# A change to a kernel

A Trainium2 kernel in raw Bass. Each change is traced through the code before it is run; then its result is given, and at the end why.

## The inputs

From the reference program:

~~~python
kernel_name = 'mk_xattn_ffn_d1_seqx_r8_ae4e09'
~~~

The reference program's inputs, by name, type and shape:

~~~text
x: float32 [8, 128, 128]
ctx_1024: float32 [8, 128, 128]
L0_xattn_wq: float32 [128, 128]
L0_xattn_bq: float32 [128]
L0_xattn_wk: float32 [128, 128]
L0_xattn_bk: float32 [128]
L0_xattn_wv: float32 [128, 128]
L0_xattn_bv: float32 [128]
L0_xattn_wo: float32 [128, 128]
L0_xattn_bo: float32 [128]
L0_ffn_norm_scale: float32 [128]
L0_ffn_gate_w: float32 [32, 128]
L0_ffn_gate_b: float32 [32]
L0_ffn_w1: float32 [32, 256, 128]
L0_ffn_b1: float32 [32, 256]
L0_ffn_w2: float32 [32, 128, 128]
L0_ffn_b2: float32 [32, 128]
~~~

## The kernel

This version passes the check below. Parts that the changes do not touch are left out, as marked.

~~~python
from contextlib import ExitStack
import numpy as np
import concourse.bass as bass
from concourse import mybir
F32 = mybir.dt.float32
BF16 = mybir.dt.bfloat16
I32 = mybir.dt.int32
U32 = mybir.dt.uint32
ALU = mybir.AluOpType
ACT = mybir.ActivationFunctionType
AX = mybir.AxisListType
P = 128
B = 8
D = 128
H = 16
DK = D // H
G = 4
HP = H // 2
E = 32
K = 4
FF = 128
TOK = B * P
C = 64
UNITS = 64
# ... lines 25 to 30 left out
PE_ROWS = (1, 3, 5, 7)
U = 4
ROW = D + 4
LIMIT = 7.0
ROUND = 3.0 * 2.0 ** 22
ALPHA = 1.702
EPS = 1e-5
# ... lines 38 to 46 stand in the diff
    c[:, C_TRI:C_TRI + P] = p[:, None] < p[None, :]
    c[:, C_IOTA:C_IOTA + E] = np.arange(E)
    c[:, C_BASE:C_BASE + E] = TOK * np.arange(E)
    b, k = np.meshgrid(np.arange(B), np.arange(K), indexing="ij")
    c[:, C_CODE:C_CODE + B * K] = (b * P * K + k).reshape(-1)[None, :] + K * p[:, None]
    c[:, C_P] = p
    c[:, C_DUMMY:C_DUMMY + TILES] = K * TOK + C * E + P * np.arange(TILES)[None, :] + p[:, None]
# ... lines 54 to 69 stand in the diff
    def sem(name):
        return ctx.enter_context(nc.semaphore(name))
    with ctx:
        routed = nc.dram_tensor("routed", (E * TOK, ROW), F32, kind="Internal").ap()
        returned = nc.dram_tensor("returned", (K * TOK + C * E + TILES * P, D), F32, kind="Internal").ap()
        x_sb = sb("x_sb", [P, B, D])
        xbo = sb("xbo", [P, B, D])
        cT_all = sb("cT_all", [P, B, P])
        yT_all = sb("yT_all", [P, B, P])
        wq_sb = sb("wq_sb", [P, D])
        wkv_sb = sb("wkv_sb", [P, 2 * D])
        wo_sb = sb("wo_sb", [P, D])
        bo_sb = sb("bo_sb", [P, D])
        sc_sb = sb("sc_sb", [P, D])
        gate_sb = sb("gate_sb", [P, E])
        gb_sb = sb("gb_sb", [P, E])
        g_sb = sb("g_sb", [P, E])
        cst = sb("cst", [P, C_END])
# ... lines 88 to 90 left out
        b_res = sb("b_res", [3 * E, 2, 2 * FF + D])
        b_part = sb("b_part", [3 * E, 3, 2 * FF + D], BF16)
# ... lines 93 to 101 stand in the diff
        st1 = sb("st1", [P, B, 6])
        mv1 = sb("mv1", [P, B, 2])
        ve1 = sb("ve1", [P, B])
        rs1 = sb("rs1", [P, B])
        half_neg = sb("half_neg", [P, B])
        y_all = sb("y_all", [P, B, D])
        kT_sb = sb("kT_sb", [P, B, P])
        qm = sb("qm", [P, B, GH, P])
# ... lines 110 to 117 stand in the diff
        on = sb("on", [P, D])
        onT = sb("onT", [P, P])
        x2 = sb("x2", [P, B, D])
        st2 = sb("st2", [P, 6])
        mv2 = sb("mv2", [P, 2])
        ve2 = sb("ve2", [P, 1])
        rs2 = sb("rs2", [P, 1])
# ... lines 125 to 127 left out
        ve3 = sb("ve3", [P, B])
        rs3 = sb("rs3", [P, B])
# ... lines 130 to 140 stand in the diff
        w_all = sb("w_all", [P, B, K])
# ... lines 142 to 150 stand in the diff
        nt = sb("nt", [UNITS, E])
        ones_e = sb("ones_e", [UNITS, E])
        incl = sb("incl", [UNITS, E])
        excl = sb("excl", [UNITS, E])
        past = sb("past", [UNITS, E])
# ... lines 156 to 176 left out
        dest_all = sb("dest_all", [P, TILES], U32)
        fin = w12_sb[:, :, :].rearrange("p e c -> p (e c)")[:, 0:B * K * D].rearrange("p (b k d) -> p b k d", b=B, k=K)
        acc = y_all
        y_slots = [pT[:, i // 2, 1, 2 * (i % 2):2 * (i % 2) + 2, :] for i in range(U)]
# ... lines 181 to 195 stand in the diff
        v_mm = sem("v_mm")
        qa_done = sem("qa_done")
# ... lines 198 to 203 stand in the diff
        wqkv_ld = sem("wqkv_ld")
        ln_ld = sem("ln_ld")
# ... lines 206 to 209 left out
        const_set = sem("const_set")
        pool_set = sem("pool_set")
# ... lines 212 to 217 left out
        xbo_done = sem("xbo_done")
# ... lines 219 to 224 left out
        v_done = sem("v_done")
# ... lines 226 to 232 left out
        o_mm = sem("o_mm")
        rden_done = sem("rden_done")
        on_done = sem("on_done")
        onT_mm = sem("onT_mm")
        onT_done = sem("onT_done")
        wo_mm = sem("wo_mm")
        x2_done = sem("x2_done")
        st2_done = sem("st2_done")
        mv2_done = sem("mv2_done")
        ve2_done = sem("ve2_done")
        rs2_done = sem("rs2_done")
        tmp_done = sem("tmp_done")
        code_set = sem("code_set")
        tT_mm = sem("tT_mm")
        tT_done = sem("tT_done")
        gate_mm = sem("gate_mm")
# ... lines 249 to 260 stand in the diff
        mv3_done = sem("mv3_done")
        ve3_done = sem("ve3_done")
# ... lines 263 to 265 left out
        wsub_done = sem("wsub_done")
        ew_done = sem("ew_done")
# ... lines 268 to 274 stand in the diff
        plan_mm = sem("plan_mm")
        tab_done = sem("tab_done")
# ... lines 277 to 311 left out
        def load_kept(engine, b):
            src = returned[0:K * TOK, :].rearrange("(b p k) d -> b p k d", k=K, p=P)
# ... lines 314 to 317 left out
        def weighted_sum(engine, bs):
            engine.wait_ge(w_done, 1)
            engine.wait_ge(xr_done, B)
            for k in range(K):
                for b in bs:
# ... lines 323 to 326 left out
                    engine.scalar_tensor_tensor(out=acc[:, b, :], in0=fin[:, b, k, :], scalar=w_all[:, b, k:k + 1],
                                                in1=acc[:, b, :] if k else xr[:, b, :],
                                                op0=ALU.mult, op1=ALU.add).then_inc(acc_done[b], 1)
        @block.sync
        def _(sp):
            x_rows = x.rearrange("(b p) d -> p b d", p=P)
            ctx_rows = ctxT.rearrange("i (b t) -> i b t", b=B)
            sp.dma_start(x_sb[:, 0:4, :], x_rows[:, 0:4]).then_inc(x_ld[0], 16)
            sp.dma_start(x_sb[:, 4:8, :], x_rows[:, 4:8]).then_inc(x_ld[1], 16)
            sp.dma_start(cst[:, :], consts).then_inc(cst_ld, 16)
# ... lines 337 to 343 stand in the diff
            sp.dma_start(b_sb[:, :], b12).then_inc(bias_ld, 16)
            sp.dma_start(routed.rearrange("(e r) c -> r e c", e=E)[0:C], blank).then_inc(filled, 16)
            sp.wait_ge(c_ld[1], 16)
            sp.wait_ge(yT_done, 2)
            for j in range(B):
                e0, e1 = j * E // B, (j + 1) * E // B
# ... lines 350 to 357 stand in the diff
                    if d == 0:
                        sp.wait_ge(tab_done, 3)
                    row_d = table(sp, mybir.EngineType.SP, 1, FIRST + 4 * d, 4, E * TOK - C)
# ... lines 361 to 365 left out
                if q >= U:
                    sp.wait_ge(xa_ld[q % U], 32 * (q // U))
                for h in range(2):
                    sp.dma_start(xt[0:C, 2 * q + h, :], routed[bass.ds(row_q[h], C), :]).then_inc(xa_ld[q % U], 16)
                if q % 2 == 1 and q < SINGLES - 1:
                    load_starts(sp, (q + 1) // 2)
                if d >= 0:
                    if d >= 2:
                        sp.wait_ge(xb_ld[d % 2], 32 * (d // 2))
                    for h in range(2):
                        sp.dma_start(xt[C:P, 2 * q + h, :], routed[bass.ds(row_d[2 + h], C), :]).then_inc(xb_ld[d % 2], 16)
            for i in range(U):
                sp.wait_ge(back[i], 32 * (PAIRS // U))
            for b in (0, 2, 4, 6):
                load_kept(sp, b)
            for b in (0, 2, 4, 6):
                store_out(sp, b)
            sp.wait_ge(out_st, 16 * B)
        @block.gpsimd
        def _(pool):
            pool.memset(half_neg[:, :], -0.5).then_inc(pool_set, 1)
# ... lines 387 to 393 stand in the diff
                pool.wait_ge(ve1_done, h + 1)
                pool.tensor_tensor(rs1[:, 4 * h:4 * h + 4], ve1[:, 4 * h:4 * h + 4], half_neg[:, 0:4],
# ... lines 396 to 407 stand in the diff
            pool.tensor_copy(b_part[:, 0, :], b_sb[:, :]).then_inc(bsplit, 1)
            pool.wait_ge(bsplit, 1)
            pool.tensor_tensor(b_res[:, 0, :], b_sb[:, :], b_part[:, 0, :], ALU.subtract).then_inc(bsplit, 1)
# ... lines 411 to 413 left out
            pool.tensor_tensor(b_res[:, 1, :], b_res[:, 0, :], b_part[:, 1, :], ALU.subtract).then_inc(bsplit, 1)
            pool.wait_ge(bsplit, 4)
            pool.tensor_copy(b_part[:, 2, :], b_res[:, 1, :]).then_inc(bsplit, 1)
            pool.wait_ge(bsplit, 5)
            pool.wait_ge(btab_set, 3)
# ... lines 419 to 449 stand in the diff
                pool.wait_ge(ysb_done, q + 1)
                pool.wait_ge(code_done, q + 1)
                pool.sem_inc(pool_turn, 1)
                for h in range(2):
                    pool.indirect_dma_start(
                        out=returned,
                        out_offset=bass.IndirectOffsetOnAxis(ap=dest_all[:, 2 * q + h:2 * q + h + 1], axis=0),
                        in_=y_slots[q % U][:, h, :], in_offset=None).then_inc(back[q % U], 16)
        @block.scalar
        def _(act):
            act.dma_start(bo_sb[:, :], bo.to_broadcast([P, D])).then_inc(ln_ld, 16)
            act.dma_start(sc_sb[:, :], scale.to_broadcast([P, D])).then_inc(ln_ld, 16)
            act.dma_start(gb_sb[:, :], gate_b.to_broadcast([P, E])).then_inc(ln_ld, 16)
            def copy(dst, src):
                return act.activation(dst, src, ACT.Copy)
            for h in range(2):
# ... lines 466 to 479 stand in the diff
                copy(v_ext[:, r % 2, :, 0:DK], v_ps.rearrange("p (h d) -> p h d", h=H)).then_inc(v_done, 1)
            def exp_half(half, r):
                act.wait_ge(st_mm[half], r + 1)
# ... lines 483 to 520 stand in the diff
                if q < PAIRS - 1:
                    act.wait_ge(xtT_mm, q + 2)
                    copy(xtT[:, 1 - par, :, :], bank[5 - par][:, 0:2 * P]).then_inc(xtT_done, 1)
                if 1 <= q < PAIRS + 1:
                    act.wait_ge(hidT_mm, q)
                    copy(hidT[:, 1 - par, :, :], bank[7 - par][:, 0:2 * P]).then_inc(hidT_done, 1)
                if q < PAIRS:
                    act.wait_ge(glu_done, q + 1)
                    act.activation(sg[:, par, :, :], glu[:, par, :, :], ACT.Sigmoid, scale=ALPHA).then_inc(sg_done, 1)
                if q >= 2:
# ... lines 531 to 533 left out
                    copy(y_slots[(q - 2) % U], bank[2 + par][:, 0:2 * D]).then_inc(ysb_done, 1)
# ... lines 535 to 539 left out
            def spread_weights(j):
                if j == 0:
                    act.wait_ge(w_done, 1)
                for m in (2 * j, 2 * j + 1):
                    r, k = m // K, m % K
                    act.activation(diag_w[:, r, k, :], ident, ACT.Copy,
                                   scale=w_all[:, PE_ROWS[r], k:k + 1]).then_inc(diag_w_done, 1)
# ... lines 547 to 560 left out
            for i, b in enumerate(PE_ROWS):
                act.wait_ge(weighed_mm, i + 1)
                copy(acc[:, b, :], bank[i][:, 0:D]).then_inc(acc_done[b], K)
                store_out(act, b)
        @block.tensor
        def _(pe):
            def busy(k, b=7):
                for _ in range(k):
                    pe.matmul(bank[b], ones_bf[:, :], ones_bf[:, None, :].to_broadcast([P, 4, P]), start=True, stop=True)
            pe.wait_ge(const_set, 1)
            busy(20)
            pe.wait_ge(cst_ld, 16)
            for b in range(B):
                if b % 4 == 0:
                    pe.wait_ge(y_done, b + 4)
# ... lines 576 to 592 stand in the diff
                return pe.matmul(bank[g][:, j * P:(j + 1) * P], qm[group(g), r, j, :], kT_sb[group(g), r, :],
                                 start=True, stop=True)
            def shift(g, j):
                pe.matmul(bank[g][:, j * P:(j + 1) * P], sel[group(g), j, :], mT_sb[group(g), :], start=True, stop=False)
# ... lines 597 to 599 left out
            def scores_block(half, row_plain, row_shifted):
                mine, other = (2 * half, 2 * half + 1), (2 - 2 * half, 3 - 2 * half)
                last = None
                for i in range(2 * GH):
                    if row_plain is not None and i < GH:
                        for g in mine:
                            last = plain(g, row_plain, i)
                        if i == GH - 1:
                            last.then_inc(s_mm[half], 1)
                    if row_shifted is not None:
# ... lines 610 to 614 left out
                        if i == 2 * GH - 1:
                            last.then_inc(st_mm[1 - half], 1)
            def weigh_values(half, par):
                for g in range(2):
                    for j in range(GH):
                        ins = pe.matmul(bank[7][32 * j:32 * j + 32, (2 * half + g) * P:(2 * half + g + 1) * P],
                                        v_ext[:, par, GH * (2 * half + g) + j, :], pT[:, half, g, j, :], start=True, stop=True)
                return ins
            def idle(s):
# ... lines 624 to 649 stand in the diff
                    pe.wait_ge(qb_done, 4)
                if 0 <= b < B:
                    pe.wait_ge(exp_done[0], b + 1)
# ... lines 653 to 724 stand in the diff
                if q >= SINGLES:
# ... lines 726 to 742 left out
            def pstep(q):
                par = q % 2
# ... lines 745 to 800 left out
        def _(dve):
            dve.memset(ones_bf[:, :], 1.0).then_inc(const_set, 1)
            dve.memset(ones_f[:, :], 1.0).then_inc(const_set, 1)
            for h in range(2):
                dve.wait_ge(x_ld[h], 16)
                for b in range(4 * h, 4 * h + 4):
                    dve.bn_stats(st1[:, b, :], x_sb[:, b, :]).then_inc(st1_done, 1)
                for b in range(4 * h, 4 * h + 4):
                    dve.wait_ge(st1_done, b + 1)
                    dve.bn_aggr(mv1[:, b, :], st1[:, b, :]).then_inc(mv1_done, 1)
                dve.wait_ge(mv1_done, 4 * h + 4)
                dve.tensor_scalar(ve1[:, 4 * h:4 * h + 4], mv1[:, 4 * h:4 * h + 4, 1], EPS, None,
                                  ALU.add).then_inc(ve1_done, 1)
            for b in range(B):
                dve.wait_ge(rs1_done, b // 4 + 1)
                dve.tensor_scalar(y_all[:, b, :], x_sb[:, b, :], mv1[:, b, 0:1], rs1[:, b:b + 1],
# ... lines 817 to 822 stand in the diff
            def take_q(h, src):
                dve.wait_ge(qb_mm, h + 1)
                for j in range(GH // 2, GH):
                    dve.tensor_scalar(qm[:, 4 * h:4 * h + 4, j, :], src.rearrange("p (b s) -> p b s", b=4),
# ... lines 827 to 904 stand in the diff
                              ALU.add).then_inc(plan_step, 1)
            dve.tensor_copy(cnt[:, :], bank[7][0:UNITS, 0:E]).then_inc(plan_step, 1)
            dve.wait_ge(plan_step, 2)
            dve.tensor_scalar(whole[:, :], share[:, :], ROUND, None, ALU.add).then_inc(plan_step, 1)
            dve.wait_ge(plan_step, 3)
            dve.tensor_scalar(nt[:, :], whole[:, :], -ROUND, 0.0, ALU.add, ALU.max).then_inc(plan_step, 1)
            dve.wait_ge(plan_step, 4)
            dve.tensor_tensor_scan(incl[:, :], ones_e[:, :], nt[:, :], 0.0, ALU.mult, ALU.add).then_inc(plan_step, 1)
            dve.wait_ge(plan_step, 5)
            dve.tensor_tensor(excl[:, :], incl[:, :], nt[:, :], ALU.subtract).then_inc(plan_step, 1)
            dve.tensor_scalar(past[:, :], incl[:, :], cst[0:UNITS, C_P:C_P + 1], None, ALU.is_le).then_inc(plan_step, 1)
            dve.wait_ge(plan_step, 7)
            dve.tensor_reduce(ecol[:, :], past[:, :], AX.X, ALU.add).then_inc(plan_step, 1)
# ... lines 918 to 982 left out
            def pstep(q):
                par = q % 2
# ... lines 985 to 1013 left out
def kernel(x, ctx_1024, L0_xattn_wq, L0_xattn_bq, L0_xattn_wk, L0_xattn_bk, L0_xattn_wv, L0_xattn_bv,
# ... lines 1015 to 1019 left out
    b1 = np.asarray(L0_ffn_b1).reshape(E, FF, 2).transpose(0, 2, 1).reshape(E, 2 * FF)
    b2 = np.asarray(L0_ffn_b2)
    arrays = {
        "x": np.asarray(x).reshape(TOK, D),
# ... lines 1024 to 1030 stand in the diff
        "w12T": np.concatenate([w1.transpose(3, 0, 2, 1).reshape(D, E, 2 * FF),
# ... lines 1032 to 1038 stand in the diff
    args = {k: nc.dram_tensor(f"in_{k}", v.shape, mybir.dt.from_np(v.dtype), kind="ExternalInput").ap()
            for k, v in arrays.items()}
    out = nc.dram_tensor("out_0", (TOK, D), F32, kind="ExternalOutput").ap()
    build(nc, out=out, **args)
    r = run_bass_kernel_spmd(nc, [{f"in_{k}": v for k, v in arrays.items()}], core_ids=[0])
    return r.results[0]["out_0"].reshape(B, P, D)
~~~

## The check

Each version is built for the chip and then run in the instruction-level simulator with its race detector on. The run must end, and the outputs must be finite and agree with the reference within bounds. A version can fail by a data race, a semaphore race, a deadlock, NaN or inf, wrong values, a read of memory that it has not written, or a refusal by the build. The simulator fills memory that was never written with NaN and refuses most reads of bytes that still belong to an earlier tile.

## Change 1, to the kernel above

~~~diff
--- before.py
+++ after.py
@@ -38,9 +38,10 @@
 C_ID, C_TRI, C_IOTA, C_BASE, C_CODE, C_P, C_DUMMY = 0, 128, 256, 288, 320, 352, 353
 C_PAIR = C_DUMMY + TILES
 C_NEXT, C_HALF, C_PART, C_MASK = C_PAIR + 1, C_PAIR + 2, C_PAIR + 3, C_PAIR + 4
-C_BQ, C_BK, C_END = C_MASK + 4, C_MASK + 8, C_MASK + 9
+C_BQ, C_BK, C_BV, C_END = C_MASK + 4, C_MASK + 8, C_MASK + 9, C_MASK + 10
 GH = H // G
-def shape_constants(bq, bk):
+SLOTS = 3
+def shape_constants(bq, bk, bv):
     c = np.zeros((P, C_END), np.float32)
     p = np.arange(P)
     c[:, C_ID:C_ID + P] = np.eye(P)
@@ -54,16 +55,17 @@
     c[:, C_NEXT] = p + 1
     c[:, C_HALF] = p % C
     c[:, C_PART] = np.where(p < 3 * E, p % E, -1)
-    c[:, C_PAIR] = p % 32
+    c[:, C_PAIR] = p % 32 // 2
     c[:, C_MASK:C_MASK + GH] = p[:, None] // DK % GH == np.arange(GH)[None, :]
     c[p, C_BQ + p // DK % GH] = bq
     c[:, C_BK] = bk
+    c[:, C_BV] = bv
     return c
 def blank_rows():
     r = np.zeros((C, E, ROW), np.float32)
     r[:, :, D] = K * TOK + C * np.arange(E)[None, :] + np.arange(C)[:, None]
     return r
-def build(nc, x, ctxT, wqT, wkvT, bv, woT, bo, scale, gateT, gate_b, w12T, b12, blank, consts, out):
+def build(nc, x, ctxT, wqT, wkvT, woT, bo, scale, gateT, gate_b, w12T, b12, blank, consts, out):
     ctx = ExitStack()
     def sb(name, shape, dt=F32):
         return ctx.enter_context(nc.sbuf_tensor(name, shape, dt))
@@ -93,9 +95,11 @@
         bias_tab = sb("bias_tab", [P, 2 * FF + D], BF16)
         oh_first = sb("oh_first", [P, E], BF16)
         oh_unit = sb("oh_unit", [P, UNITS], BF16)
-        bv_row = sb("bv_row", [1, D])
         tri_bf = sb("tri_bf", [P, P], BF16)
-        sel = sb("sel", [P, GH, P])
+        sel = sb("sel", [P, GH, P], BF16)
+        id_bf = sb("id_bf", [P, P], BF16)
+        less_base = sb("less_base", [P, E], BF16)
+        bo_full = sb("bo_full", [P, D])
         ones_bf = sb("ones_bf", [P, P], BF16)
         ones_f = sb("ones_f", [P, P])
         ident = cst[:, C_ID:C_ID + P]
@@ -110,8 +114,10 @@
         diag_w = qm[:, 0:len(PE_ROWS), :, :]
         v_ext = sb("v_ext", [P, 2, H, 32])
         table_ahead = sb("table_ahead", [P, 1])
-        mx = sb("mx", [P, G, 32])
-        mT_sb = sb("mT_sb", [P, P])
+        mx = sb("mx", [P, G, 32], BF16)
+        mx_words = mx[:, :, :].bitcast(F32)
+        mx_parts = mx[:, :, :].rearrange("p g (c two) -> p g c two", two=2)
+        mT_sb = sb("mT_sb", [P, P], BF16)
         pT = sb("pT", [P, 2, 2, HP // 2, P])
         oT = sb("oT", [P, G, P])
         rden = sb("rden", [P, H, 1])
@@ -130,11 +136,10 @@
         a3 = sb("a3", [P, B])
         c3 = sb("c3", [P, B])
         tmp = sb("tmp", [P, D])
-        rows = sb("rows", [P, 2, K, ROW])
+        rows = sb("rows", [P, SLOTS, K, ROW])
         tT = sb("tT", [P, P])
-        top = sb("top", [P, 8])
+        top = sb("top", [P, B, 8])
         topi = sb("topi", [P, 8], U32)
-        top_all = sb("top_all", [P, B, K])
         ew = sb("ew", [P, B, K])
         sw = sb("sw", [P, B])
         rsw = sb("rsw", [P, B])
@@ -142,9 +147,8 @@
         hot = sb("hot", [P, K, E])
         m_bf = sb("m_bf", [P, E], BF16)
         m_sum = sb("m_sum", [P, E], BF16)
-        place = sb("place", [P, E])
         pl_hot = sb("pl_hot", [P, K, E])
-        pos = sb("pos", [P, 2, K], U32)
+        pos = sb("pos", [P, SLOTS, K], U32)
         cnt = sb("cnt", [UNITS, E])
         share = sb("share", [UNITS, E])
         whole = sb("whole", [UNITS, E])
@@ -181,15 +185,15 @@
         scores = [ctx.enter_context(nc.psum_tensor(f"scores{i}", [P, 1024], F32)) for i in range(2)]
         bank = [scores[0][:, 0:512], scores[0][:, 512:1024], scores[1][:, 0:512], scores[1][:, 512:1024]]
         bank += [ctx.enter_context(nc.psum_tensor(f"bank{i}", [P, 512], F32))[:, :] for i in range(4, 8)]
-        mT_ps = bank[6][:, 0:P]
-        v_ps = bank[6][:, P:P + D]
-        onT_ps = bank[5][:, 0:P]
+        mT_ps = [bank[4][:, 0:P], bank[6][:, 0:P]]
+        v_ps = bank[7][:, 0:D]
+        onT_ps = bank[6][:, P:2 * P]
         wo_ps = bank[5][:, P:P + D]
         tT_ps = bank[5][:, 2 * P:3 * P]
         g_ps = bank[5][:, 3 * P:3 * P + E]
-        rank_ps = bank[7][:, 0:E]
+        rank_ps = bank[6][:, 2 * P:2 * P + E]
+        bo_ps = bank[6][:, 3 * P:4 * P]
         cst_ld = sem("cst_ld")
-        bv_ld = sem("bv_ld")
         qa_mm = sem("qa_mm")
         qb_mm = sem("qb_mm")
         kT_mm = sem("kT_mm")
@@ -198,6 +202,9 @@
         qb_done = sem("qb_done")
         kT_done = sem("kT_done")
         max_done = [sem("max_done0"), sem("max_done1")]
+        split_done = [sem("split_done0"), sem("split_done1")]
+        bo_mm = sem("bo_mm")
+        bo_done = sem("bo_done")
         mT_mm = [sem("mT_mm0"), sem("mT_mm1")]
         mT_done = [sem("mT_done0"), sem("mT_done1")]
         rows_done = sem("rows_done")
@@ -249,12 +256,10 @@
         g_done = sem("g_done")
         top_done = sem("top_done")
         topi_done = sem("topi_done")
-        keep_done = sem("keep_done")
         hot_done = sem("hot_done")
         m_done = sem("m_done")
         rank_mm = sem("rank_mm")
         msum_done = sem("msum_done")
-        place_done = sem("place_done")
         plhot_done = sem("plhot_done")
         pos_done = sem("pos_done")
         st3_done = sem("st3_done")
@@ -268,7 +273,7 @@
         sw_done = sem("sw_done")
         rsw_done = sem("rsw_done")
         w_done = sem("w_done")
-        sent = [sem("sent0"), sem("sent1")]
+        sent = [sem(f"sent{i}") for i in range(SLOTS)]
         cnt_mm = sem("cnt_mm")
         plan_step = sem("plan_step")
         diag_done = sem("diag_done")
@@ -337,7 +342,6 @@
             sp.dma_start(cT_all[:, 0:4, :], ctx_rows[:, 0:4]).then_inc(c_ld[0], 16)
             sp.dma_start(wkv_sb[:, :], wkvT).then_inc(wqkv_ld, 16)
             sp.dma_start(wq_sb[:, :], wqT).then_inc(wqkv_ld, 16)
-            sp.dma_start(bv_row[:, :], bv).then_inc(bv_ld, 16)
             sp.dma_start(cT_all[:, 4:8, :], ctx_rows[:, 4:8]).then_inc(c_ld[1], 16)
             sp.dma_start(wo_sb[:, :], woT).then_inc(wo_ld, 16)
             sp.dma_start(gate_sb[:, :], gateT).then_inc(wo_ld, 16)
@@ -350,8 +354,8 @@
                 sp.dma_start(w12_sb[:, e0:e1, :], w12T[:, e0:e1, :]).then_inc(ffw_ld, 16)
             sp.wait_ge(tab_done, 1)
             row_a = table(sp, mybir.EngineType.SP, 1, 0, 4, E * TOK - C)
-            for par in range(2):
-                sp.wait_ge(sent[par], 16 * K * (B // 2))
+            for i in range(SLOTS):
+                sp.wait_ge(sent[i], 16 * K * len(range(i, B, SLOTS)))
             for q in range(PAIRS):
                 d = q - SINGLES
                 if d >= 0:
@@ -387,7 +391,6 @@
             pool.memset(v_ext[:, :, :, :], 0.0).then_inc(pool_set, 1)
             pool.memset(mx[:, :, :], 0.0).then_inc(pool_set, 1)
             pool.memset(rows[:, :, :, :], 0.0).then_inc(pool_set, 1)
-            pool.memset(m_sum[:, :], 0.0).then_inc(msum_done, 1)
             pool.wait_ge(pool_set, 4)
             pool.memset(v_ext[:, :, :, DK:DK + 1], 1.0).then_inc(pool_set, 1)
             for h in range(2):
@@ -396,12 +399,14 @@
                                    ALU.pow).then_inc(rs1_done, 1)
             pool.wait_ge(x_ld[0], 16)
             pool.wait_ge(x_ld[1], 16)
-            pool.wait_ge(ln_ld, 48)
-            pool.tensor_tensor(xbo[:, :, :], x_sb[:, :, :], bo_sb[:, None, :].to_broadcast([P, B, D]),
+            pool.wait_ge(cst_ld, 16)
+            pool.tensor_scalar(m_sum[:, :], cst[:, C_BASE:C_BASE + E], 1.0 / P, None, ALU.mult).then_inc(msum_done, 1)
+            pool.tensor_scalar(less_base[:, :], cst[:, C_BASE:C_BASE + E], -1.0 / P, None, ALU.mult).then_inc(msum_done, 1)
+            pool.wait_ge(bo_done, 1)
+            pool.tensor_tensor(xbo[:, :, :], x_sb[:, :, :], bo_full[:, None, :].to_broadcast([P, B, D]),
                                ALU.add).then_inc(xbo_done, 1)
             pool.memset(bias_tab[:, :], 0.0).then_inc(btab_set, 1)
             pool.memset(aside[:, :], 0.0).then_inc(btab_set, 1)
-            pool.wait_ge(cst_ld, 16)
             pool.tensor_scalar(oh_first[:, :], cst[:, C_IOTA:C_IOTA + E], cst[:, C_PART:C_PART + 1], None,
                                ALU.is_equal).then_inc(btab_set, 1)
             pool.wait_ge(bias_ld, 16)
@@ -419,31 +424,34 @@
             for j in range(3):
                 pool.tensor_copy(bias_tab[E * j:E * (j + 1), :], b_part[E * j:E * (j + 1), j, :]).then_inc(btab_set, 1)
                 pool.wait_ge(btab_set, 4 + j)
-            def scatter(r, ks):
-                for k in ks:
+            def scatter(r):
+                for k in range(K):
                     pool.indirect_dma_start(
-                        out=routed, out_offset=bass.IndirectOffsetOnAxis(ap=pos[:, r % 2, k:k + 1], axis=0),
-                        in_=rows[:, r % 2, k, :], in_offset=None).then_inc(sent[r % 2], 16)
-            for s in range(B + 2):
-                c, d = s - 2, s - 1
-                if c >= 0:
-                    if c >= 2:
-                        pool.wait_ge(sent[c % 2], 16 * K * (c // 2))
+                        out=routed, out_offset=bass.IndirectOffsetOnAxis(ap=pos[:, r % SLOTS, k:k + 1], axis=0),
+                        in_=rows[:, r % SLOTS, k, :], in_offset=None).then_inc(sent[r % SLOTS], 16)
+            for s in range(B + 3):
+                c, e = s - 2, s - 3
+                if 0 <= c < B:
+                    pool.wait_ge(mv2_done, c + 1)
+                    if c >= 1:
+                        pool.wait_ge(rows_done, c)
+                        pool.wait_ge(g_done, c)
+                    pool.tensor_scalar(ve2[:, :], mv2[:, 1:2], 1.0 + EPS, EPS * EPS, ALU.mult, ALU.add).then_inc(ve2_done, 1)
+                    pool.wait_ge(ve2_done, c + 1)
+                    pool.tensor_tensor(rs2[:, :], ve2[:, :], half_neg[:, 0:1], ALU.pow).then_inc(rs2_done, 1)
+                if e >= 0:
+                    if e >= SLOTS:
+                        pool.wait_ge(sent[e % SLOTS], 16 * K * (e // SLOTS))
                     pool.sem_inc(pool_turn, 1)
-                    pool.tensor_copy(rows[:, c % 2, :, D], cst[:, C_CODE + K * c:C_CODE + K * (c + 1)]).then_inc(code_set, 1)
-                    pool.wait_ge(rank_mm, c + 1)
+                    pool.tensor_copy(rows[:, e % SLOTS, :, D], cst[:, C_CODE + K * e:C_CODE + K * (e + 1)]).then_inc(code_set, 1)
+                    pool.wait_ge(rank_mm, e + 1)
                     pool.tensor_tensor(m_sum[:, :], m_sum[:, :], m_bf[:, :], ALU.add).then_inc(msum_done, 1)
-                    pool.wait_ge(code_set, c + 1)
-                    pool.wait_ge(rows_done, c + 1)
-                    pool.wait_ge(pos_done, c + 1)
+                    pool.wait_ge(code_set, e + 1)
+                    pool.wait_ge(rows_done, e + 1)
+                    pool.wait_ge(pos_done, e + 1)
                     pool.wait_ge(filled, 16)
                     pool.sem_inc(pool_turn, 1)
-                    scatter(c, (0,))
-                if 0 <= d < B:
-                    pool.wait_ge(ve2_done, d + 1)
-                    pool.tensor_tensor(rs2[:, :], ve2[:, :], half_neg[:, 0:1], ALU.pow).then_inc(rs2_done, 1)
-                if c >= 0:
-                    scatter(c, (1, 2, 3))
+                    scatter(e)
             pool.wait_ge(ve3_done, 1)
             pool.tensor_tensor(rs3[:, :], ve3[:, :], half_neg[:, :], ALU.pow).then_inc(rs3_done, 1)
             for q in range(PAIRS):
@@ -466,14 +474,13 @@
                 act.wait_ge(yT_mm, h + 1)
                 copy(yT_all[:, 4 * h:4 * h + 4, :], bank[h]).then_inc(yT_done, 1)
             def take_q(h, src):
-                act.wait_ge(qa_mm, h + 1)
                 for j in range(GH // 2):
                     act.activation(qm[:, 4 * h:4 * h + 4, j, :], src.rearrange("p (b s) -> p b s", b=4), ACT.Identity,
                                    bias=cst[:, C_BQ + j:C_BQ + j + 1],
                                    scale=cst[:, C_MASK + j:C_MASK + j + 1]).then_inc(qa_done, 1)
-            def take_k(h):
+            def take_k(h, src):
                 act.wait_ge(kT_mm, h + 1)
-                act.activation(kT_sb[:, 4 * h:4 * h + 4, :], bank[4].rearrange("p (b s) -> p b s", b=4), ACT.Identity,
+                act.activation(kT_sb[:, 4 * h:4 * h + 4, :], src.rearrange("p (b s) -> p b s", b=4), ACT.Identity,
                                bias=cst[:, C_BK:C_BK + 1]).then_inc(kT_done, 1)
             def take_v(r):
                 act.wait_ge(v_mm, r + 1)
@@ -483,38 +490,53 @@
                 act.activation(pT[:, half, :, :, :], scores[half][:, :].rearrange("p (j i s) -> p j i s", j=2, i=HP // 2),
                                ACT.Exp, scale=float(DK) ** -0.5).then_inc(exp_done[half], 1)
             act.wait_ge(cst_ld, 16)
-            take_k(0)
+            take_k(0, bank[4])
+            act.wait_ge(qa_mm, 1)
             take_q(0, bank[2])
             act.wait_ge(pool_set, 5)
             take_v(0)
-            for s in range(B + 2):
+            for s in range(B + 3):
                 a, b, c = s, s - 1, s - 2
+                if 0 <= c < B:
+                    act.wait_ge(onT_mm, c + 1)
+                    copy(onT[:, :], onT_ps).then_inc(onT_done, 1)
                 if 0 <= b < B:
                     exp_half(1, b)
                 if s == 0:
-                    take_k(1)
-                if c >= 0:
-                    act.wait_ge(tT_mm, c + 1)
-                    copy(tT[:, :], tT_ps).then_inc(tT_done, 1)
+                    take_k(1, bank[5])
+                if a < B:
+                    act.wait_ge(mT_mm[0], a + 1)
+                    copy(mT_sb[0:64, :], mT_ps[0][0:64, :]).then_inc(mT_done[0], 1)
                 if 0 <= b < B:
                     act.wait_ge(pv_mm, b + 1)
                     copy(oT[:, :, :], bank[7]).then_inc(oT_done, 1)
+                if s == 1:
+                    act.wait_ge(qb_done, 4)
+                    take_q(1, bank[5])
+                if 0 <= c < B:
+                    act.wait_ge(wo_mm, c + 1)
+                    copy(x2[:, c, :], wo_ps).then_inc(x2_done, 1)
+                    if c >= SLOTS:
+                        act.wait_ge(sent[c % SLOTS], 16 * K * (c // SLOTS))
+                    act.wait_ge(tmp_done, c + 1)
+                    act.wait_ge(rs2_done, c + 1)
+                    act.activation(rows[:, c % SLOTS, :, 0:D], tmp[:, None, :].to_broadcast([P, K, D]), ACT.Copy,
+                                   scale=rs2[:, 0:1]).then_inc(rows_done, 1)
                 if a < B:
                     exp_half(0, a)
+                if 0 <= c < B:
+                    act.wait_ge(tT_mm, c + 1)
+                    copy(tT[:, :], tT_ps).then_inc(tT_done, 1)
+                if a < B:
                     act.wait_ge(mT_mm[1], a + 1)
-                    copy(mT_sb[64:128, :], mT_ps[64:128, :]).then_inc(mT_done[1], 1)
+                    copy(mT_sb[64:128, :], mT_ps[1][64:128, :]).then_inc(mT_done[1], 1)
                 if a < B - 1:
                     take_v(a + 1)
-                if s == 0:
-                    take_q(1, bank[5])
-                if 0 <= b < B:
-                    act.wait_ge(onT_mm, b + 1)
-                    copy(onT[:, :], onT_ps).then_inc(onT_done, 1)
             act.wait_ge(wsub_done, 1)
             act.activation(ew[:, :, :], ew[:, :, :], ACT.Exp).then_inc(ew_done, 1)
             act.activation(table_ahead[:, :], half_neg[:, 0:1], ACT.Sigmoid)
-            for par in range(2):
-                act.wait_ge(sent[par], 16 * K * (B // 2))
+            for i in range(SLOTS):
+                act.wait_ge(sent[i], 16 * K * len(range(i, B, SLOTS)))
             load_starts(act, 0)
             def pstep(q):
                 par = q % 2
@@ -576,17 +598,12 @@
                 ins = pe.transpose(bank[b // 4][:, (b % 4) * P:(b % 4 + 1) * P], y_all[:, b, :], ident)
                 if b % 4 == 3:
                     ins.then_inc(yT_mm, 1)
-            def project_k(h):
-                pe.matmul(bank[4], wkv_sb[:, 0:D], cT_all[:, 4 * h:4 * h + 4, :], start=True, stop=True).then_inc(kT_mm, 1)
+            def project_k(h, dst):
+                pe.matmul(dst, wkv_sb[:, 0:D], cT_all[:, 4 * h:4 * h + 4, :], start=True, stop=True).then_inc(kT_mm, 1)
             def project_q(h, dst):
                 return pe.matmul(dst, wq_sb[:, :], yT_all[:, 4 * h:4 * h + 4, :], start=True, stop=True)
-            def project_half(h, qa, qb):
-                project_k(h)
-                project_q(h, qa).then_inc(qa_mm, 1)
-                project_q(h, qb).then_inc(qb_mm, 1)
             def project_v(r):
-                pe.matmul(v_ps, ones_f[0:1, :], bv_row[0:1, :], start=True, stop=False)
-                pe.matmul(v_ps, cT_all[:, r, :], wkv_sb[:, D:2 * D], start=False, stop=True).then_inc(v_mm, 1)
+                pe.matmul(v_ps, cT_all[:, r, :], wkv_sb[:, D:2 * D], start=True, stop=True).then_inc(v_mm, 1)
             def group(g):
                 return slice(32 * g, 32 * g + 32)
             def plain(g, r, j):
@@ -624,26 +641,28 @@
                 if s >= B:
                     busy(2, 0)
             def turn_max(half, r):
-                pe.wait_ge(max_done[half], r + 1)
-                pe.matmul(mT_ps[64 * half:64 * half + 64, :], mx[:, 2 * half:2 * half + 2, :], ident,
+                pe.wait_ge(split_done[half], r + 1)
+                pe.matmul(mT_ps[half][64 * half:64 * half + 64, :], mx[:, 2 * half:2 * half + 2, :], id_bf[:, :],
                           start=True, stop=True).then_inc(mT_mm[half], 1)
             pe.wait_ge(wqkv_ld, 32)
             pe.wait_ge(c_ld[0], 16)
             pe.wait_ge(yT_done, 1)
-            project_half(0, bank[2], bank[3])
-            pe.wait_ge(bv_ld, 16)
-            pe.wait_ge(const_set, 2)
+            project_k(0, bank[4])
+            project_q(0, bank[2]).then_inc(qa_mm, 1)
+            project_q(0, bank[3]).then_inc(qb_mm, 1)
             project_v(0)
             pe.wait_ge(yT_done, 2)
             pe.wait_ge(c_ld[1], 16)
             pe.wait_ge(wo_ld, 32)
-            busy(4)
-            for s in range(B + 2):
-                a, b, c = s, s - 1, s - 2
+            pe.matmul(bo_ps, cst[:, C_BV:C_BV + 1].to_broadcast([P, P]), wo_sb[:, :], start=True, stop=True).then_inc(bo_mm, 1)
+            busy(4, 0)
+            for s in range(B + 3):
+                a, b, c, e = s, s - 1, s - 2, s - 3
                 if s == 0:
                     pe.wait_ge(kT_done, 1)
                     pe.wait_ge(qa_done, 2)
                     pe.wait_ge(qb_done, 2)
+                    pe.wait_ge(const_set, 5)
                 if s == 4:
                     pe.wait_ge(kT_done, 2)
                     pe.wait_ge(qa_done, 4)
@@ -653,72 +672,72 @@
                     pe.wait_ge(mT_done[1], b + 1)
                 scores_block(0, a if a < B else None, b if 0 <= b < B else None)
                 if s == 0:
-                    project_k(1)
-                    pe.wait_ge(const_set, 5)
+                    project_k(1, bank[5])
+                if 0 <= c < B:
+                    if c == 0:
+                        pe.wait_ge(bo_done, 1)
+                    pe.wait_ge(on_done, c + 1)
+                    pe.transpose(onT_ps, on[:, :], ident).then_inc(onT_mm, 1)
+                idle(s)
                 if 0 <= b < B:
                     if b >= 1:
                         pe.wait_ge(oT_done, b)
-                    if b >= 2:
-                        pe.wait_ge(place_done, b - 1)
-                    if b == 0:
-                        pe.wait_ge(qb_done, 4)
-                    pe.wait_ge(v_done, b + 1)
+                    pe.wait_ge(v_done, min(b + 2, B))
                     weigh_values(0, b % 2)
+                if 0 <= c < B:
+                    if c == 0:
+                        pe.wait_ge(xbo_done, 1)
+                        pe.wait_ge(qa_done, 4)
+                    else:
+                        pe.wait_ge(g_done, c)
+                    pe.matmul(wo_ps, ident, xbo[:, c, :], start=True, stop=False)
+                    pe.wait_ge(onT_done, c + 1)
+                    pe.matmul(wo_ps, onT[:, :], wo_sb[:, :], start=False, stop=True).then_inc(wo_mm, 1)
                 idle(s)
-                if c >= 0:
-                    pe.wait_ge(tmp_done, c + 1)
-                    pe.transpose(tT_ps, tmp[:, :], ident).then_inc(tT_mm, 1)
                 if a < B:
-                    pe.wait_ge(v_done, a + 1)
                     turn_max(0, a)
-                idle(s)
-                if c >= 0:
-                    pe.wait_ge(tT_done, c + 1)
-                    pe.matmul(g_ps, tT[:, :], gate_sb[:, :], start=True, stop=True).then_inc(gate_mm, 1)
                 if 0 <= b < B:
                     pe.wait_ge(exp_done[1], b + 1)
                     weigh_values(1, b % 2).then_inc(pv_mm, 1)
+                if e >= 0:
+                    pe.wait_ge(m_done, e + 1)
+                    pe.wait_ge(msum_done, e + 2)
+                    pe.matmul(rank_ps, tri_bf[:, :], m_bf[:, :], start=True, stop=False)
+                    pe.matmul(rank_ps, ones_bf[:, :], m_sum[:, :], start=False, stop=True).then_inc(rank_mm, 1)
+                idle(s)
                 if a < B:
                     pe.wait_ge(mT_done[0], a + 1)
                     scores_block(1, a, a)
-                idle(s)
+                if s == 0:
+                    pe.wait_ge(kT_done, 2)
+                    project_q(1, bank[5]).then_inc(qb_mm, 1)
                 if 0 <= b < B:
                     pe.wait_ge(oT_done, b + 1)
-                    if b == 0:
-                        pe.wait_ge(kT_done, 2)
                     for g in range(G):
                         ins = pe.transpose(bank[4][:, g * P:(g + 1) * P], oT[:, g, :], ident)
                     ins.then_inc(o_mm, 1)
+                if a < B - 1:
+                    project_v(a + 1)
                 idle(s)
-                if c >= 0:
-                    pe.wait_ge(m_done, c + 1)
-                    pe.wait_ge(msum_done, c + 1)
-                    pe.matmul(rank_ps, tri_bf[:, :], m_bf[:, :], start=True, stop=False)
-                    pe.matmul(rank_ps, ones_bf[:, :], m_sum[:, :], start=False, stop=True).then_inc(rank_mm, 1)
-                if a < B - 1:
-                    pe.wait_ge(mT_done[0], a + 1)
-                    if s == 0:
-                        project_q(1, bank[5]).then_inc(qa_mm, 1)
-                    project_v(a + 1)
+                if 0 <= c < B:
+                    pe.wait_ge(tmp_done, c + 1)
+                    pe.wait_ge(x2_done, c + 1)
+                    pe.transpose(tT_ps, tmp[:, :], ident).then_inc(tT_mm, 1)
                 if a < B:
+                    if e >= 0:
+                        pe.wait_ge(plhot_done, e + 1)
                     turn_max(1, a)
-                if s == 0:
-                    project_q(1, bank[7]).then_inc(qb_mm, 1)
-                if 0 <= b < B:
-                    idle(s)
-                    pe.wait_ge(on_done, b + 1)
-                    if b == 0:
-                        pe.wait_ge(qa_done, 4)
-                    pe.transpose(onT_ps, on[:, :], ident).then_inc(onT_mm, 1)
-                    idle(s)
-                    pe.wait_ge(onT_done, b + 1)
-                    pe.matmul(wo_ps, onT[:, :], wo_sb[:, :], start=True, stop=True).then_inc(wo_mm, 1)
-            pe.wait_ge(msum_done, B + 1)
-            pe.wait_ge(place_done, B)
-            pe.matmul(bank[7][0:UNITS, 0:E], ones_bf[:, 0:UNITS], m_sum[:, :], start=True, stop=True).then_inc(cnt_mm, 1)
+                idle(s)
+                if 0 <= c < B:
+                    pe.wait_ge(tT_done, c + 1)
+                    pe.matmul(g_ps, tT[:, :], gate_sb[:, :], start=True, stop=True).then_inc(gate_mm, 1)
+            pe.wait_ge(msum_done, B + 2)
+            pe.matmul(bank[7][0:UNITS, 0:E], ones_bf[:, 0:UNITS], m_sum[:, :], start=True, stop=False)
+            pe.matmul(bank[7][0:UNITS, 0:E], ones_bf[:, 0:UNITS], less_base[:, :], start=False, stop=True).then_inc(cnt_mm, 1)
             pe.wait_ge(plan_step, 2)
             busy(9)
             pe.wait_ge(diag_done, 1)
+            pe.wait_ge(plhot_done, B)
             pe.matmul(bank[6][:, 0:4 * UNITS], ones_f[0:UNITS, :], diag[:, :, :], start=True, stop=True).then_inc(plan_mm, 1)
             def turn_rows(q):
                 pe.wait_ge(xa_ld[q % U], 32 * (q // U + 1))
@@ -817,6 +836,7 @@
                                   ALU.subtract, ALU.mult).then_inc(y_done, 1)
             dve.wait_ge(cst_ld, 16)
             dve.tensor_copy(tri_bf[:, :], cst[:, C_TRI:C_TRI + P]).then_inc(const_set, 1)
+            dve.tensor_copy(id_bf[:, :], ident).then_inc(const_set, 1)
             dve.tensor_scalar(sel[:, :, :], cst[:, C_IOTA:C_IOTA + GH, None].to_broadcast([P, GH, P]),
                               cst[:, C_PAIR:C_PAIR + 1], -1.0, ALU.is_equal, ALU.mult).then_inc(const_set, 1)
             dve.memset(ones_e[:, :], 1.0).then_inc(const_set, 1)
@@ -827,78 +847,79 @@
                                       cst[:, C_MASK + j:C_MASK + j + 1], cst[:, C_BQ + j:C_BQ + j + 1],
                                       ALU.mult, ALU.add).then_inc(qb_done, 1)
             def row_max(half, r):
+                mine = slice(2 * half, 2 * half + 2)
                 dve.wait_ge(s_mm[half], r + 1)
-                dve.tensor_reduce(mx[:, 2 * half:2 * half + 2, 0:GH],
-                                  scores[half][:, :].rearrange("p (g j t) -> p g j t", g=2, j=GH),
+                if r >= 1:
+                    dve.wait_ge(mT_mm[half], r)
+                dve.tensor_reduce(mx_words[:, mine, 0:GH], scores[half][:, :].rearrange("p (g j t) -> p g j t", g=2, j=GH),
                                   AX.X, ALU.max).then_inc(max_done[half], 1)
+                dve.wait_ge(max_done[half], r + 1)
+                dve.tensor_tensor(mx_parts[:, mine, 0:GH, 0], mx_words[:, mine, 0:GH], mx_parts[:, mine, 0:GH, 1],
+                                  ALU.subtract).then_inc(split_done[half], 1)
             take_q(0, bank[3])
-            dve.wait_ge(pool_set, 5)
-            dve.wait_ge(xbo_done, 1)
+            dve.wait_ge(bo_mm, 1)
             dve.wait_ge(ln_ld, 48)
-            for s in range(B + 2):
-                a, b, c = s, s - 1, s - 2
+            dve.tensor_tensor(bo_full[:, :], bo_ps, bo_sb[:, :], ALU.add).then_inc(bo_done, 1)
+            dve.wait_ge(pool_set, 4)
+            for s in range(B + 3):
+                a, b, c, e = s, s - 1, s - 2, s - 3
                 if a < B:
                     row_max(0, a)
-                    dve.wait_ge(mT_mm[0], a + 1)
-                    dve.tensor_copy(mT_sb[0:64, :], mT_ps[0:64, :]).then_inc(mT_done[0], 1)
-                if c >= 0:
+                if e >= 0:
+                    dve.wait_ge(hot_done, e + 1)
+                    dve.wait_ge(msum_done, e + 2)
+                    with nc.allow_low_precision(reason="sums of at most four zeros and ones are exact"):
+                        dve.tensor_reduce(m_bf[:, :], hot[:, :, :].rearrange("p k e -> p e k"), AX.X,
+                                          ALU.add).then_inc(m_done, 1)
+                if 0 <= c < B:
+                    dve.wait_ge(wo_mm, c + 1)
+                    dve.bn_stats(st2[:, :], wo_ps).then_inc(st2_done, 1)
+                    dve.wait_ge(st2_done, c + 1)
+                    if c >= 1:
+                        dve.wait_ge(ve2_done, c)
+                    dve.bn_aggr(mv2[:, :], st2[:, :]).then_inc(mv2_done, 1)
+                    dve.wait_ge(mv2_done, c + 1)
+                    if c >= 1:
+                        dve.wait_ge(tT_mm, c)
+                        dve.wait_ge(rows_done, c)
+                    dve.scalar_tensor_tensor(out=tmp[:, :], in0=wo_ps, scalar=mv2[:, 0:1],
+                                             in1=sc_sb[:, :], op0=ALU.subtract, op1=ALU.mult).then_inc(tmp_done, 1)
+                if e >= 0:
+                    dve.wait_ge(rank_mm, e + 1)
+                    dve.tensor_tensor(pl_hot[:, :, :], hot[:, :, :], rank_ps[:, None, :].to_broadcast([P, K, E]),
+                                      ALU.mult).then_inc(plhot_done, 1)
+                    dve.wait_ge(plhot_done, e + 1)
+                    if e >= SLOTS:
+                        dve.wait_ge(sent[e % SLOTS], 16 * K * (e // SLOTS))
+                    with nc.allow_low_precision(reason="row numbers below 2**15 are exact"):
+                        dve.tensor_reduce(pos[:, e % SLOTS, :], pl_hot[:, :, :], AX.X, ALU.add).then_inc(pos_done, 1)
+                if a < B:
+                    row_max(1, a)
+                if s == 0:
+                    take_q(1, bank[5])
+                if 0 <= b < B:
+                    o16 = bank[4].rearrange("p (h d) -> p h d", h=H)
+                    dve.wait_ge(o_mm, b + 1)
+                    dve.reciprocal(rden[:, :, :], o16[:, :, DK:DK + 1]).then_inc(rden_done, 1)
+                    dve.wait_ge(rden_done, b + 1)
+                    if b >= 1:
+                        dve.wait_ge(onT_mm, b)
+                    dve.tensor_tensor(on[:, :].rearrange("p (h d) -> p h d", h=H), o16[:, :, 0:DK],
+                                      rden[:, :, :].to_broadcast([P, H, DK]), ALU.mult).then_inc(on_done, 1)
+                if 0 <= c < B:
                     dve.wait_ge(gate_mm, c + 1)
                     dve.wait_ge(rs2_done, c + 1)
                     dve.scalar_tensor_tensor(out=g_sb[:, :], in0=g_ps, scalar=rs2[:, 0:1], in1=gb_sb[:, :],
                                              op0=ALU.mult, op1=ALU.add).then_inc(g_done, 1)
                     dve.wait_ge(g_done, c + 1)
                     dve.sem_inc(dve_turn, 1)
-                    dve.max(top[:, :], g_sb[:, :]).then_inc(top_done, 1)
+                    dve.max(top[:, c, :], g_sb[:, :]).then_inc(top_done, 1)
                     dve.wait_ge(top_done, c + 1)
-                    dve.max_index(topi[:, :], top[:, :], g_sb[:, :]).then_inc(topi_done, 1)
-                    dve.tensor_copy(top_all[:, c, :], top[:, 0:K]).then_inc(keep_done, 1)
+                    dve.max_index(topi[:, :], top[:, c, :], g_sb[:, :]).then_inc(topi_done, 1)
                     dve.wait_ge(topi_done, c + 1)
                     dve.tensor_tensor(hot[:, :, :], cst[:, None, C_IOTA:C_IOTA + E].to_broadcast([P, K, E]),
                                       topi[:, 0:K, None].to_broadcast([P, K, E]), ALU.is_equal).then_inc(hot_done, 1)
-                    dve.wait_ge(hot_done, c + 1)
-                    dve.wait_ge(msum_done, c + 1)
-                    with nc.allow_low_precision(reason="sums of at most four zeros and ones are exact"):
-                        dve.tensor_reduce(m_bf[:, :], hot[:, :, :].rearrange("p k e -> p e k"), AX.X,
-                                          ALU.add).then_inc(m_done, 1)
-                if a < B:
-                    row_max(1, a)
-                if s == 0:
-                    take_q(1, bank[7])
-                if 0 <= b < B:
-                    o16 = bank[4].rearrange("p (h d) -> p h d", h=H)
-                    dve.wait_ge(o_mm, b + 1)
-                    dve.reciprocal(rden[:, :, :], o16[:, :, DK:DK + 1]).then_inc(rden_done, 1)
-                    dve.wait_ge(rden_done, b + 1)
-                    dve.tensor_tensor(on[:, :].rearrange("p (h d) -> p h d", h=H), o16[:, :, 0:DK],
-                                      rden[:, :, :].to_broadcast([P, H, DK]), ALU.mult).then_inc(on_done, 1)
-                if c >= 0:
-                    if c >= 2:
-                        dve.wait_ge(sent[c % 2], 16 * K * (c // 2))
-                    dve.tensor_scalar(rows[:, c % 2, :, 0:D], tmp[:, None, :].to_broadcast([P, K, D]), rs2[:, 0:1], None,
-                                      ALU.mult).then_inc(rows_done, 1)
-                    dve.wait_ge(rank_mm, c + 1)
-                    dve.tensor_tensor(place[:, :], rank_ps, cst[:, C_BASE:C_BASE + E], ALU.add).then_inc(place_done, 1)
-                    dve.wait_ge(place_done, c + 1)
-                    dve.tensor_tensor(pl_hot[:, :, :], hot[:, :, :], place[:, None, :].to_broadcast([P, K, E]),
-                                      ALU.mult).then_inc(plhot_done, 1)
-                    dve.wait_ge(plhot_done, c + 1)
-                    with nc.allow_low_precision(reason="row numbers below 2**15 are exact"):
-                        dve.tensor_reduce(pos[:, c % 2, :], pl_hot[:, :, :], AX.X, ALU.add).then_inc(pos_done, 1)
-                if 0 <= b < B:
-                    dve.wait_ge(wo_mm, b + 1)
-                    dve.tensor_tensor(x2[:, b, :], wo_ps, xbo[:, b, :], ALU.add).then_inc(x2_done, 1)
-                    dve.wait_ge(x2_done, b + 1)
-                    dve.bn_stats(st2[:, :], x2[:, b, :]).then_inc(st2_done, 1)
-                    dve.wait_ge(st2_done, b + 1)
-                    dve.bn_aggr(mv2[:, :], st2[:, :]).then_inc(mv2_done, 1)
-                    dve.wait_ge(mv2_done, b + 1)
-                    dve.tensor_scalar(ve2[:, :], mv2[:, 1:2], 1.0 + EPS, EPS * EPS, ALU.mult, ALU.add).then_inc(ve2_done, 1)
-                    if c >= 0:
-                        dve.wait_ge(rows_done, c + 1)
-                    dve.scalar_tensor_tensor(out=tmp[:, :], in0=x2[:, b, :], scalar=mv2[:, 0:1],
-                                             in1=sc_sb[:, :], op0=ALU.subtract, op1=ALU.mult).then_inc(tmp_done, 1)
-            dve.wait_ge(keep_done, B)
-            dve.tensor_tensor(ew[:, :, :], top_all[:, :, :], top_all[:, :, 0:1].to_broadcast([P, B, K]),
+            dve.tensor_tensor(ew[:, :, :], top[:, :, 0:K], top[:, :, 0:1].to_broadcast([P, B, K]),
                               ALU.subtract).then_inc(wsub_done, 1)
             dve.wait_ge(cnt_mm, 1)
             dve.tensor_scalar(share[:, :], bank[7][0:UNITS, 0:E], 1.0 / C, 0.5 / C - 0.5 - 1.0 / C, ALU.mult,
@@ -1024,7 +1045,6 @@
         "ctxT": np.asarray(ctx_1024).reshape(TOK, D).T,
         "wqT": np.asarray(L0_xattn_wq).T,
         "wkvT": np.concatenate([np.asarray(L0_xattn_wk).T, np.asarray(L0_xattn_wv).T], axis=1),
-        "bv": np.asarray(L0_xattn_bv).reshape(1, D),
         "woT": np.asarray(L0_xattn_wo).T, "bo": np.asarray(L0_xattn_bo).reshape(1, D),
         "scale": np.asarray(L0_ffn_norm_scale).reshape(1, D),
         "gateT": np.asarray(L0_ffn_gate_w).T, "gate_b": np.asarray(L0_ffn_gate_b).reshape(1, E),
@@ -1032,7 +1052,7 @@
                                 np.asarray(L0_ffn_w2).transpose(2, 0, 1)], axis=2),
         "b12": np.tile(np.concatenate([b1, b2], axis=1), (3, 1)),
         "blank": blank_rows(),
-        "consts": shape_constants(np.asarray(L0_xattn_bq), np.asarray(L0_xattn_bk)),
+        "consts": shape_constants(np.asarray(L0_xattn_bq), np.asarray(L0_xattn_bk), np.asarray(L0_xattn_bv)),
     }
     arrays = {k: np.ascontiguousarray(v) for k, v in arrays.items()}
     nc = bacc.Bacc("TRN2", target_bir_lowering=False, num_devices=1)
~~~

### Trace

1. Hunks in order.
 - Constants: `C_BV` added, `C_PAIR` column becomes `p % 32 // 2`, `bv` leaves `build`.
 - Buffers: `bv_row` out; `sel`, `mx`, `mT_sb` to BF16; `id_bf`, `less_base`, `bo_full` in; views `mx_words`, `mx_parts`; `rows` and `pos` with 3 slots; `top` per row; `top_all`, `place` out.
 - PSUM: `mT_ps` in banks 4 and 6, `v_ps` in bank 7, `onT_ps`, `rank_ps`, `bo_ps` in bank 6.
 - Semaphores: `split_done`, `bo_mm`, `bo_done`, third `sent` in; `bv_ld`, `keep_done`, `place_done` out.
 - Pool: seeds `m_sum`, takes `ve2`, scatters at e = s-3.
 - ACT: takes `x2`, `rows`, the first half of `mT_sb`.
 - PE: adds `xbo` by `ident`, reordered over B+3 trips.
 - DVE: splits maxima, reordered.

2. Constants. `C_BQ` covers C_MASK+4..7, `C_BK` +8, `C_BV` +9, `C_END` +10. No overlap. SBUF grows by about 0.9 KiB per partition, mainly `rows` +2112 B against `sel` -1024 B; the growth is small. Semaphores rise by two.

3. Is the two-part maximum right? `mx` is [P,4,32] BF16, so `mx_words` is [P,4,16] F32. The reduce writes words 0..3. After `dve.wait_ge(max_done[half], r + 1)` the subtract writes the low half as word minus high half, reading each word before replacing its low half. Columns 2j and 2j+1 then hold residual and truncated maximum. After transposition they are partitions 32g+2j and 32g+2j+1, which `p % 32 // 2 == j` selects. Both parts are BF16 values, so `mT_sb` loses nothing. The residual's rounding shifts a whole softmax row equally. Columns 8..31 are zero from Pool's memset, ordered by `dve.wait_ge(pool_set, 4)`. Reuse is held by `mT_mm[half] >= r`. Both matmul operands are BF16. Closed.

4. Constants ready? DVE increments `const_set` first for `ones_bf`, `ones_f`, `tri_bf`, `id_bf`, `sel`: five, then for `ones_e`, and PE waits 5 at s=0. Closed.

5. Value bias. `bo_ps[m,n]` is the sum over k of bv[k]·wo[k,n]; normalised weights sum to one, so moving `bv` past attention is valid. PE has waited `cst_ld` and `wo_ld` 32. DVE adds `bo_sb` after `bo_mm` and `ln_ld` 48; Pool builds `xbo` after `bo_done`; PE reads it after `xbo_done`. Closed.

6. Is `m_sum` exact in BF16? The seed is 1024e/128 = 8e, at most 248; eight rows add at most 8, giving 256, exact. The ones matmul restores 1024e plus earlier counts. `less_base` removes it for `cnt_mm`. Pool makes `msum_done` 2 before the loop, then e+3 after row e. PE and DVE wait e+2, meaning rows up to e-1 are included; the end waits B+2 = 10. Pool updates only after `rank_mm >= e+1`. Closed.

7. Slots. Scatter 0, 1, 2 use `sent[0..2]`; e=3 waits `sent[0] >= 64`, e=6 waits 128, e=7 waits `sent[1] >= 128`. ACT's rows write and DVE's pos write carry the same waits. Four DMAs of 16 make 64 and a slot never has two rows in flight. Final waits are 192, 192, 128 for 3, 3, 2 rows. Closed.

8. Bank 7. `project_v(1)` at s=0 follows `kT_done` 2, which ACT raises after `take_v(0)`. At s=1, `weigh_values(0)` waits `v_done` 2; at s=8 it waits min(9,8)=8. `project_v(a+1)` follows `oT_done >= b+1`. `v_ext` slot (a+1)%2 equals b%2, but `v_mm` comes after both weighings on PE, whose matmuls complete in order. `busy(4, 0)` and `idle` use bank 0: the first follows `yT_done` 2, the second at s=8 follows `exp_done[0] >= 8`. Closed.

9. Bank 4. `turn_max(0,a)` waits `split_done[0]`, raised by DVE after its reads of the previous o transposes. The transposes follow `mT_done[0] >= a+1`. At s=8 there is no turn; `on_done >= 7` covers the previous reads. Closed.

10. Bank 6. `bo_ps` is read before `split_done[1]` can reach 1. The `on` transpose follows `mT_done[1]`; rank follows `onT_done`; `turn_max(1,a)` waits `plhot_done >= e+1`. That wait vanishes at s=8: can the transpose at s=9 meet DVE's read for e=5? It waits `on_done >= 8`, which DVE raises after that read. Rank 7 at s=10 waits `m_done >= 8`, after the e=6 read. The plan matmul waits `plhot_done` B. Closed.

11. Bank 5. k half 1 is read before `kT_done` 2, then q is projected; DVE reads, then ACT after `qb_done` 4; c=0 waits `qa_done` 4. Later `wo_ps` waits `g_done >= c`, tT waits both `tmp_done` and `x2_done`, gate waits `tT_done`. No write meets a reader. However, ACT's `copy(x2[:, c, :], wo_ps)` and DVE's `bn_stats`/`scalar_tensor_tensor` both follow `wo_mm` with nothing between them. The Trainium skill's PSUM page counts simultaneous ScalarE and VectorE reads of one bank and quadrant as a collision. As memory accesses they are two reads, so no ordinary race arises; whether the detector counts the bank overlap is not settled by the code. This stays an open risk.

12. SBUF reuse. `tmp` waits `tT_mm >= c` and `rows_done >= c`; `rs2` waits `rows_done` and `g_done`; `mv2` waits `ve2_done >= c`; `on` waits `onT_mm >= b`. `onT` and `tT` are rewritten only after a later PE instruction signals. `m_bf` waits `msum_done`; `hot` is rewritten after `plhot_done`. `x2` now comes from ACT, yet `x2_done` → PE tT → `gate_mm` → DVE orders later DVE readers. Closed.

13. Cycles? Middle trip s=5 (a=5,b=4,c=3,e=2): PE blocks, transposes `on` 3 (from s=4), ACT copies `onT`, PE forms wo and turns half 0, ACT copies the turn, PE weighs and ranks e=2 using `hot` from s=4. DVE does tmp, then plhot, then `row_max(1)`. Pool gives `rs2` from `mv2_done` before its scatter; ACT's `sent[0] >= 64` concerns scatter 0, issued at Pool's s=3. ACT then does rows, exp, tT, second turn. Every wait looks to an earlier point. Trips s=9 and s=10 drain with `on_done` 8, `m_done` 7 and 8. No cycle.

14. Weighing. Values, counts, slots and waits agree. The riskiest new access is the shared read of `wo_ps`; its next writer is held by `pe.wait_ge(x2_done, c + 1)` beside `tmp_done`, leaving only a read against a read. A bank conflict report is the main way to fail, followed by a builder objection to the overlapping BF16 view. The forecast is a pass.

Verdict before the run: it passes the check (chance of passing: 80 in 100).

### Result

The version failed with a data race.

~~~text
PsumBankConflict: PSUM bank conflict (core 0): Activation READ(bank5) and the earlier DVE READ(bank5) both use PSUM bank 5, partitions 0-31, and nothing orders them: the earlier instruction is DVE instruction #52 and engine Activation is only synchronized with DVE instructions through #49.
Prior Instruction I-4070 : DVE TensorScalarPtr wait:S[mv2_done]>=1 out=[dt.float32@tmp_set:[[128, 128], [1, 128]]] in=[dt.float32@bank5_set+128:[[512, 128], [1, 128]], dt.float32@mv2_set:[[2, 128], [1, 1]], dt.float32@sc_sb_set:[[128, 128], [1, 128]]] op0=AluOpType.subtract reverse0=False op1=AluOpType.mult reverse1=False apply_transpose=False is_tensor_scalar_addr=False is_scalar_tensor_tensor=True is_tensor_tensor_scan=False negate_second_output=False  update:S[tmp_done]++1
Current Instruction I-1127 : ACT Activation wait:S[wo_mm]>=1 out=[dt.float32@x2_set:[[1024, 128], [1, 128]]] in=[dt.float32@bank5_set+128:[[512, 128], [1, 128]], 0, 1, 0] func=ActivationFunctionType.Copy  update:S[x2_done]++1
~~~

## Trying a fix

Step 11 names this risk: I-1127 is ACT's `copy(x2[:, c, :], wo_ps)`, behind `wo_mm` only; I-4070, DVE #52, is the `scalar_tensor_tensor` that raises `tmp_done`. Both read bank 5. ACT is ordered only through #49, so the copy needs `tmp_done`.

~~~diff
--- before.py
+++ after.py
@@ -516,4 +516,5 @@
                 if 0 <= c < B:
                     act.wait_ge(wo_mm, c + 1)
+                    act.wait_ge(tmp_done, c + 1)
                     copy(x2[:, c, :], wo_ps).then_inc(x2_done, 1)
                     if c >= SLOTS:
~~~

`tmp_done` at c+1 follows both DVE reads of `wo_ps`, and PE's next write to bank 5 already waits for `x2_done`. No cycle appears: `tmp` needs only `rows_done` and `tT_mm` of the previous row, and ACT waited for the same count before writing `rows` anyway. Banks 4, 6 and 7 recount as ordered. The remaining risk is a second fault that the stopped run hid, in the split maxima or in the left-out tail. Chance of passing: 85 in 100.

The patched version passed the check.

The run confirms that the `tmp_done` wait before the `x2` copy removes the conflict and brings no deadlock; the patched version was not run on a chip. It cures the fault and gives up only the overlap of ACT's copy with DVE's reads. The later `tmp_done` wait is now redundant. The forecast's "`tmp` needs only `rows_done` and `tT_mm` of the previous row" is false: it also needs `wo_mm` and `mv2_done` of its own row, and `bn_aggr` waits for the previous `ve2_done`.

## Why change 1 failed

The deciding rule comes from the message and the Trainium skill's PSUM page: two engines on one bank and quadrant need an order, reads against reads included. On a chip an overlap would do harm: the page reports `PSUM_COLLISION`, status 1004 and wrong data for colliding ScalarE and VectorE reads. In the kernel before the change, DVE alone read `wo_ps`, once per row to form `x2`; `bn_stats` and the `scalar_tensor_tensor` read `x2` in SBUF, so no second engine read `wo_ps`.

The trace in hindsight. Step 11 found the exact pair and even cited the PSUM page, then set it aside with "As memory accesses they are two reads, so no ordinary race arises" and called it "an open risk". Step 14 reduced it to "leaving only a read against a read" and forecast a pass. The result shows that the check reports a PSUM bank conflict as a data race. The printed order already showed the missing edge: ACT's `tmp_done` wait stands after the copy.

Step 11's "No write meets a reader" holds but is not enough, since a bank also needs order among readers on different engines. Step 14's remark that `pe.wait_ge(x2_done, c + 1)` holds the next writer does not help either: it orders the next PE write, not ACT against DVE. The patched version leaves that wait as it is and adds the order between the two readers.

To carry over. When a change makes ScalarE read a PSUM bank and quadrant that VectorE also reads, find a semaphore wait, or a chain of them, that orders the two reads with each other, whatever the bytes. A shared wait on the matmul that filled the bank orders neither reader against the other.
